# A change to a kernel

A Trainium2 kernel in Tile for eight cores. Each change is traced through the code before it is run; then its result is given, and at the end why.

## The reference

~~~python
import numpy as np
import jax
import jax.numpy as jnp
def _softmax(x, axis=-1):
    return jax.nn.softmax(x, axis=axis)
def _gelu(x):
    return jax.nn.gelu(x, approximate=True)
def _silu(x):
    return jax.nn.silu(x)
def _sigmoid(x):
    return jax.nn.sigmoid(x)
def _layernorm(x, axis=-1, eps=1e-05):
    m = jnp.mean(x, axis=axis, keepdims=True)
    v = jnp.var(x, axis=axis, keepdims=True)
    return (x - m) / jnp.sqrt(v + eps)
def _scatter_add(tgt, idx, src, axis=0):
    return tgt.at[idx].add(src)
def _segment_sum(src, seg, n):
    return jax.ops.segment_sum(src, seg, n)
kernel_name = 'mk_seq_preln_d1_jaxref_r8_f7ae14'
def setup_float32(seed: int=0):
    np.random.seed(seed)
    _w = jnp.asarray
    def _L0_attn_setup():
        import jax, jax.numpy as jnp
        import numpy as np
        DIM = 128
        HEADS = 16
        NEG = 10000000000.0
        def split_heads(v, heads):
            b, s, d = v.shape
            hd = d // heads
            v = v.reshape(b, s, hd, heads)
            return jnp.transpose(v, (0, 3, 1, 2))
        def merge_heads(v):
            b, h, s, hd = v.shape
            v = jnp.transpose(v, (0, 2, 3, 1))
            return v.reshape(b, s, h * hd)
        key = jax.random.key(0)
        kx, kq, kk, kv, ko = jax.random.split(key, 5)
        x = jax.random.normal(kx, (2, 256, DIM), dtype=jnp.float32)
        qw = 0.05 * jax.random.normal(kq, (DIM, DIM), dtype=jnp.float32)
        kw = 0.05 * jax.random.normal(kk, (DIM, DIM), dtype=jnp.float32)
        vw = 0.05 * jax.random.normal(kv, (DIM, DIM), dtype=jnp.float32)
        ow = 0.05 * jax.random.normal(ko, (DIM, DIM), dtype=jnp.float32)
        return {'x': x, 'qw': qw, 'kw': kw, 'vw': vw, 'ow': ow}
    _L0_attn_in = _L0_attn_setup()
    def _L0_ffn_setup():
        import jax, jax.numpy as jnp
        import numpy as np
        D_MODEL, D_FF, N_EXPERTS, TOP_K = (128, 512, 8, 2)
        B, S = (2, 256)
        key = jax.random.key(0)
        ks = jax.random.split(key, 7)
        scale = 0.02
        return {'x': jax.random.normal(ks[0], (B, S, D_MODEL), dtype=jnp.float32), 'W1': jax.random.normal(ks[1], (N_EXPERTS, D_MODEL, D_FF), dtype=jnp.float32) * scale, 'b1': jnp.zeros((N_EXPERTS, D_FF), dtype=jnp.float32), 'W2': jax.random.normal(ks[2], (N_EXPERTS, D_FF, D_MODEL), dtype=jnp.float32) * scale, 'b2': jnp.zeros((N_EXPERTS, D_MODEL), dtype=jnp.float32), 'Wg': jax.random.normal(ks[3], (D_MODEL, N_EXPERTS), dtype=jnp.float32) * scale, 'bg': jnp.zeros((N_EXPERTS,), dtype=jnp.float32)}
    _L0_ffn_in = _L0_ffn_setup()
    _d = {'L0_attn_x': _L0_attn_in['x'], 'L0_attn_qw': _L0_attn_in['qw'], 'L0_attn_kw': _L0_attn_in['kw'], 'L0_attn_vw': _L0_attn_in['vw'], 'L0_attn_ow': _L0_attn_in['ow'], 'L0_ffn_W1': _L0_ffn_in['W1'], 'L0_ffn_b1': _L0_ffn_in['b1'], 'L0_ffn_W2': _L0_ffn_in['W2'], 'L0_ffn_b2': _L0_ffn_in['b2'], 'L0_ffn_Wg': _L0_ffn_in['Wg'], 'L0_ffn_bg': _L0_ffn_in['bg']}
    _x0 = _d['L0_attn_x']
    _d['L0_attn_x'] = jax.random.normal(jax.random.fold_in(jax.random.key(0), 1), (4, 512, 128), dtype=_x0.dtype)
    del _x0
    return _d
def reference_float32(L0_attn_x, L0_attn_qw, L0_attn_kw, L0_attn_vw, L0_attn_ow, L0_ffn_W1, L0_ffn_b1, L0_ffn_W2, L0_ffn_b2, L0_ffn_Wg, L0_ffn_bg):
    def _L0_attn_ref(x, qw, kw, vw, ow):
        import jax, jax.numpy as jnp
        import numpy as np
        DIM = 128
        HEADS = 16
        NEG = 10000000000.0
        def split_heads(v, heads):
            b, s, d = v.shape
            hd = d // heads
            v = v.reshape(b, s, hd, heads)
            return jnp.transpose(v, (0, 3, 1, 2))
        def merge_heads(v):
            b, h, s, hd = v.shape
            v = jnp.transpose(v, (0, 2, 3, 1))
            return v.reshape(b, s, h * hd)
        b, s, d = x.shape
        Q = split_heads(x @ qw, HEADS)
        K = split_heads(x @ kw, HEADS)
        V = split_heads(x @ vw, HEADS)
        score = jnp.einsum('bhqd,bhkd->bhqk', Q, K) / jnp.sqrt(jnp.float32(d))
        causal = jnp.tril(jnp.ones((1, 1, s, s), dtype=score.dtype))
        score = score - NEG * (1.0 - causal)
        weights = jax.nn.softmax(score, axis=-1)
        attn = jnp.einsum('bhqk,bhkd->bhqd', weights, V)
        return merge_heads(attn) @ ow
    def _L0_ffn_ref(x, W1, b1, W2, b2, Wg, bg):
        import jax, jax.numpy as jnp
        import numpy as np
        D_MODEL, D_FF, N_EXPERTS, TOP_K = (128, 512, 8, 2)
        B, S = (2, 256)
        Bx, Sx, d = x.shape
        E = W1.shape[0]
        logits = jnp.einsum('bsd,de->bse', x, Wg) + bg
        topk_scores, topk_idx = jax.lax.top_k(logits, TOP_K)
        topk_scores = jax.nn.softmax(topk_scores, axis=-1)
        tokens = x.reshape(-1, d)
        idx_flat = topk_idx.reshape(-1, TOP_K)
        sc_flat = topk_scores.reshape(-1, TOP_K)
        comb = (jax.nn.one_hot(idx_flat, E, dtype=x.dtype) * sc_flat[..., None]).sum(axis=1)
        h = jnp.einsum('td,edf->etf', tokens, W1) + b1[:, None, :]
        even = (jnp.arange(E) % 2 == 0)[:, None, None]
        a = jnp.where(even, jax.nn.gelu(h, approximate=False), jax.nn.silu(h))
        y = jnp.einsum('etf,efd->etd', a, W2) + b2[:, None, :]
        out = jnp.einsum('te,etd->td', comb, y)
        return out.reshape(Bx, Sx, d)
    x = L0_attn_x
    x = x + _L0_attn_ref(_layernorm(x, axis=-1), L0_attn_qw, L0_attn_kw, L0_attn_vw, L0_attn_ow)
    x = x + _L0_ffn_ref(_layernorm(x, axis=-1), L0_ffn_W1, L0_ffn_b1, L0_ffn_W2, L0_ffn_b2, L0_ffn_Wg, L0_ffn_bg)
    return x
_drawn_inputs = setup_float32
def setup_float32(seed=0):
    import zlib
    import numpy as np
    out = dict(_drawn_inputs(seed))
    spreads = {'L0_ffn_b1': (0.0, 0.461), 'L0_ffn_b2': (0.0, 0.1), 'L0_ffn_bg': (0.0, 0.1)}
    factors = {'L0_attn_qw': 8.0, 'L0_attn_kw': 8.0}
    for name, (base, spread) in spreads.items():
        noise = np.random.default_rng([zlib.crc32(name.encode()), seed]).standard_normal(out[name].shape)
        drawn = base * np.exp(spread * noise) if base else spread * noise
        out[name] = jnp.asarray(drawn.astype(out[name].dtype))
    for name, factor in factors.items():
        out[name] = (out[name] * factor).astype(out[name].dtype)
    return out
def setup_inputs():
    return {k: jnp.asarray(v).astype(jnp.bfloat16) for k, v in setup_float32(0).items()}
def reference(**inputs):
    out = reference_float32(**{k: v.astype(jnp.float32) for k, v in inputs.items()})
    return jax.tree.map(lambda v: v.astype(jnp.bfloat16), out)
~~~

## The kernel

This version passes the check below.

~~~python
import contextlib
import numpy as np
import ml_dtypes
import concourse.bass as bass
from concourse import mybir
from concourse.libnrt import (
    PhysicalAddress,
    get_dma_mask_from_physical,
    logical_to_physical_core_id,
)
BF = mybir.dt.bfloat16
F32 = mybir.dt.float32
AF = mybir.ActivationFunctionType
OP = mybir.AluOpType
ET = mybir.EngineType
H, HD, E = 16, 8, 8
EPS = 1e-5
def bc(ap, dim, n):
    shape = list(ap.shape)
    shape[dim] = n
    return ap.broadcast_to(shape)
def input_shard_spec():
    return {"L0_attn_x": (("core_a", "core_b"), None, None)}
def _masks():
    m = np.zeros((2, 128, 64), dtype=np.float32)
    pk = np.arange(64)[:, None]
    pq = np.arange(64)[None, :]
    for own in range(2):
        for kp in range(2):
            keep = (2 * pk + kp) <= (2 * pq + own)
            m[own, kp * 64 : (kp + 1) * 64] = np.where(keep, 3.0e38, 0.0)
    return m.astype(ml_dtypes.bfloat16)
def _masks_q():
    m = np.zeros((2, 128, 2, 128), dtype=np.float32)
    pq = np.arange(128)[:, None]
    for own in range(2):
        for b in range(2):
            for kp in range(2):
                keep = 2 * (64 * b + np.arange(64)[None, :]) + kp <= 2 * pq + own
                m[own, :, b, kp * 64 : (kp + 1) * 64] = np.where(keep, 3.0e38, -3.0e38)
    return m.astype(ml_dtypes.bfloat16)
LO, HI = 1.0e-30, 1.0e30
def _head_mask():
    s = 1.0 / np.sqrt(np.float32(128.0))
    r = np.arange(128)
    m = np.zeros((128, 4), dtype=np.float32)
    m[r, (r % 32) // 8] = s
    return m
def kernel(tc, ins, outs):
    nc = tc.nc
    x = ins["L0_attn_x"]
    out = outs[0]
    mask_d = nc.inline_tensor(_masks(), name="mask_c")
    maskq_d = nc.inline_tensor(_masks_q(), name="maskq_c")
    ident_d = nc.inline_tensor(np.eye(128, dtype=np.float32).astype(ml_dtypes.bfloat16), name="ident_c")
    cst = np.zeros((128, 24), dtype=np.float32)
    cst[:, 0:8] = -np.arange(8, dtype=np.float32) * 2.0 ** -21
    cst[:, 8:16] = np.where(np.arange(8) % 2 == 0, 0.5, 0.25)
    cst[:, 16:20] = _head_mask()
    cst_d = nc.inline_tensor(cst, name="const_c")
    zero_d = nc.inline_tensor(np.zeros((1, 4104), dtype=ml_dtypes.bfloat16), name="zero_c")
    with contextlib.ExitStack() as es:
        sb = es.enter_context(tc.sbuf_pool(name="sb", bufs=1))
        ps = es.enter_context(tc.psum_pool(name="ps", bufs=3))
        pm = es.enter_context(tc.psum_pool(name="pm", bufs=2))
        _body(tc, nc, ins, x, out, (mask_d, maskq_d), ident_d, cst_d, zero_d, es, sb, ps, pm)
def _body(tc, nc, ins, x, out, masks_d, ident_d, cst_d, zero_d, es, sb, ps, pm):
    es.enter_context(tc.manual_schedule(engines={ET.PE, ET.Activation, ET.DVE, ET.Pool, ET.SP}))
    mask_d, maskq_d = masks_d
    V_, S_, G_, T_, Y_ = nc.vector, nc.scalar, nc.gpsimd, nc.tensor, nc.sync
    x_all = [sb.tile([128, 2, 128], BF, name=f"x_all{j}") for j in range(2)]
    xv = x[0].rearrange("(j p r) d -> j p r d", j=2, p=128, r=2)
    wk = sb.tile([128, 128], BF, name="wk")
    wq = sb.tile([128, 128], BF, name="wq")
    wv = sb.tile([128, 128], BF, name="wv")
    wo = sb.tile([128, 128], BF, name="wo")
    ident = sb.tile([128, 128], BF, name="ident")
    cg = sb.tile([128, 24], F32, name="cg")
    mask = sb.tile([128, 64], BF, name="mask")
    maskq = sb.tile([128, 256], BF, name="maskq")
    x_own = sb.tile([128, 2, 128], BF, name="x_own")
    w1 = sb.tile([128, E, 512], BF, name="w1")
    w1b = sb.tile([128, E, 512], BF, name="w1b")
    wg = sb.tile([128, 8], BF, name="wg")
    wgb = sb.tile([128, 8], BF, name="wgb")
    w2 = sb.tile([128, E, 4, 128], BF, name="w2")
    b2 = sb.tile([128, E, 128], BF, name="b2")
    w1v = ins["L0_ffn_W1"][:, :, :].rearrange("e d f -> d e f")
    hm = cg[:, 16:20]
    Y_.dma_start(out=x_all[0][:], in_=xv[0])
    S_.dma_start(out=x_all[1][:], in_=xv[1])
    G_.dma_start(out=ident[:], in_=ident_d[:])
    Y_.dma_start(out=wk[:], in_=ins["L0_attn_kw"][:, :])
    S_.dma_start(out=wq[:], in_=ins["L0_attn_qw"][:, :])
    G_.dma_start(out=cg[:], in_=cst_d[:])
    S_.preload_act_table_set("natural_log_exp_and_others")
    par64 = (T_.partition_id() % 2) * 64
    Y_.dma_start(out=wv[:], in_=ins["L0_attn_vw"][:, :])
    G_.dma_start(out=wg[1:128, :], in_=ins["L0_ffn_Wg"][1:128, :])
    G_.dma_start(out=wg[0:1, :], in_=ins["L0_ffn_bg"][:].rearrange("(o e) -> o e", o=1))
    G_.memset(wgb[0:1, :], 0.0)
    G_.dma_start(out=wgb[1:128, :], in_=bc(ins["L0_ffn_Wg"][0:1, :], 0, 127))
    par_s = Y_.partition_id() % 2
    Y_.dma_start(out=mask[:], in_=mask_d[bass.ds(par_s, 1)].rearrange("o p q -> (o p) q"))
    xo = x[0].rearrange("(j p r) d -> r p j d", j=2, p=128, r=2)
    def big(hlf):
        e4 = slice(1 - hlf, 8, 2)
        Y_.dma_start(out=w1[1:128, e4, :], in_=w1v[1:128, e4, :])
        Y_.dma_start(out=w1b[1:128, e4, :], in_=bc(w1v[0:1, e4, :], 0, 127))
    def late_loads():
        Y_.dma_start(out=b2[0:1], in_=ins["L0_ffn_b2"][:, :].rearrange("(o e) d -> o e d", o=1))
        Y_.dma_start(out=w1[0:1, :, :], in_=ins["L0_ffn_b1"][:, :].rearrange("(o e) f -> o e f", o=1))
        Y_.dma_start(out=w1b[0:1, :, :], in_=zero_d[:, 0:4096].rearrange("o (e f) -> o e f", e=8))
        big(0)
        Y_.dma_start(out=x_own[:], in_=xo[bass.ds(par_s, 1)].rearrange("o p j d -> (o p) j d"))
        Y_.dma_start(out=wo[:], in_=ins["L0_attn_ow"][:, :])
        big(1)
        Y_.dma_start(out=w2[:], in_=ins["L0_ffn_W2"][:, :, :].rearrange("e (p f) d -> p e f d", f=4))
        Y_.dma_start(out=maskq[:], in_=maskq_d[bass.ds(par_s, 1)].rearrange("o q b k -> (o q) (b k)"))
    warm = sb.tile([128, 512], BF, name="warm")
    KT = sb.tile([128, 4, 128], BF, name="KT")
    V = sb.tile([128, 4, H, 9], BF, name="V")
    P0 = [sb.tile([128, 4, 256], BF, name=f"P0_{r}") for r in range(4)]
    P1 = [sb.tile([128, 2, 512], BF, name=f"P1_{r}") for r in range(8)]
    G = sb.tile([128, 4, 2, 2, 128], BF, name="G")
    xn2 = [sb.tile([128, 128], BF, name=f"xn2_{j}") for j in range(2)]
    ones = sb.tile([128, 1], BF, name="ones")
    epsc = sb.tile([128, 1], F32, name="epsc")
    mh = sb.tile([128, 1], F32, name="mh")
    V_.memset(warm[:], 0.0)
    V_.memset(epsc[:], EPS)
    V_.memset(mh[:], -0.5)
    wps = ps.tile([128, 2, 512], F32, name="wps", tag="s")
    def dummy(n, cols=512):
        for _ in range(n):
            T_.matmul(wps[:, 0, 0:cols], warm[:, 0:128], warm[:, 0:cols], start=True, stop=True)
    dummy(4)
    for t in P0 + P1:
        V_.memset(t[:, :, 0:64], 0.0)
    V_.memset(V[:, :, :, 8:9], 1.0)
    for j in range(2):
        V_.memset(xn2[j][:, 0:1], 1.0)
    V_.memset(b2[:], 0.0)
    V_.memset(ones[:], 1.0)
    late_loads()
    xT = sb.tile([128, 4, 128], BF, name="xT")
    Qx = [sb.tile([128, 4, 128], BF, name=f"Qx{j}") for j in range(2)]
    wq_p = sb.tile([128, 128], BF, name="wqp")
    wk_p = sb.tile([128, 128], BF, name="wkp")
    wv_p = wv[:].rearrange("k (d h) -> k h d", h=H)
    mv = [sb.tile([128, 2, 2], F32, name=f"mv{j}") for j in range(2)]
    rs = [sb.tile([128, 2, 1], F32, name=f"rs{j}") for j in range(2)]
    xn = [sb.tile([128, 2, 128], BF, name=f"xn{j}") for j in range(2)]
    def stats(j):
        st = sb.tile([128, 2, 6], F32, name=f"st{j}")
        for r in range(2):
            V_.bn_stats(st[:, r, :], x_all[j][:, r, :])
        for r in range(2):
            V_.bn_aggr(mv[j][:, r, :], st[:, r, :])
        S_.activation(rs[j][:], mv[j][:, :, 1:2], AF.Ln, bias=epsc[:], scale=1.0)
        S_.activation(rs[j][:], rs[j][:], AF.Exp, scale=-0.5)
    def norm(j, r):
        V_.tensor_scalar(xn[j][:, r, :], x_all[j][:, r, :], mv[j][:, r, 0:1], rs[j][:, r, :], OP.subtract, OP.mult)
    def trans(j):
        pt_ = ps.tile([128, 2048], BF, name="pt", tag="s")
        pt = pt_[:, 0:256].rearrange("p (r q) -> p r q", r=2)
        for r in range(2):
            T_.transpose(pt[:, r, :], xn[j][:, r, :], ident[:])
        return pt
    def xt_evac(j, pt):
        V_.tensor_copy(
            xT[:, 2 * j : 2 * j + 2, :].rearrange("d b (r q) -> d r b q", r=2),
            pt.rearrange("d r (b q) -> d r b q", b=2),
        )
    def kq_mm(j):
        if j == 0:
            pk = pm.tile([128, 512], F32, name="pk", tag="m")[:]
            pq = pm.tile([128, 512], F32, name="pq", tag="m")[:]
        else:
            pkq = pm.tile([128, 512], F32, name="pkq", tag="m")
            pk, pq = pkq[:, 0:256], pkq[:, 256:384]
        T_.matmul(pk[:, 0:256], wk_p[:], xT[:, 2 * j : 2 * j + 2, :])
        T_.matmul(pq[:, 0:128], wq_p[:], xT[:, 2 * j : 2 * j + 2, bass.ds(par64, 64)])
        return pk, pq
    def k_evac(eng, j, pk):
        eng(KT[:, 2 * j : 2 * j + 2, :], pk[:, 0:256].rearrange("p (b k) -> p b k", b=2))
    def q_evac(j, pq, i0, n):
        V_.tensor_tensor(
            Qx[j][:, i0 : i0 + n, :],
            bc(pq[:, 0:128].unsqueeze(1), 1, n),
            bc(hm[:, i0 : i0 + n].unsqueeze(2), 2, 128),
            OP.mult,
        )
    def v_mm(j):
        pv = pm.tile([128, 2, 128], F32, name="pv", tag="m")
        for b in range(2):
            T_.matmul(pv[:, b, :], xT[:, 2 * j + b, :], wv_p)
        return pv
    def v_evac(j, pv):
        V_.tensor_copy(
            V[:, 2 * j : 2 * j + 2, :, 0:8].rearrange("k b h d -> k (b h) d"),
            pv[:].rearrange("k b (h d) -> k (b h) d", d=8),
        )
    attn = [sb.tile([128, 128], BF, name=f"attn{j}") for j in range(2)]
    rounds = [(0, gp, ip) for ip in range(2) for gp in range(2)] + [(1, gp, i) for i in range(4) for gp in range(2)]
    O = [None, None]
    m1 = mask[:].unsqueeze(1)
    def S1(dst, g, i, j, blk, q0):
        T_.matmul(
            dst,
            KT[32 * g : 32 * g + 32, blk, :],
            Qx[j][32 * g : 32 * g + 32, i, q0:128],
            start=True,
            stop=True,
            skip_group_check=True,
        )
    def S(r):
        j, _, ip = rounds[r]
        s = [ps.tile([128, 2, 512], F32, name="s", tag="s") for _ in range(2)]
        if j == 0:
            for i2 in range(2):
                for blk, c0, q0, n in ((0, 64, 0, 128), (1, 0, 64, 64)):
                    for g in range(4):
                        c = 192 * i2 + c0
                        S1(s[g // 2][:, g % 2, c : c + n], g, 2 * ip + i2, 0, blk, q0)
        else:
            for blk, c0, q0, n in ((3, 0, 64, 64), (2, 64, 0, 128), (0, 192, 0, 128), (1, 320, 0, 128)):
                for g in range(4):
                    S1(s[g // 2][:, g % 2, c0 : c0 + n], g, ip, 1, blk, q0)
        return s
    def ex(r, s):
        j = rounds[r][0]
        if j == 0:
            S_.activation(
                P0[r][:].rearrange("k (g i) c -> k g i c", g=2)[:, :, :, 64:256],
                s[:, :, 0:384].rearrange("k g (i c) -> k g i c", i=2),
                AF.Exp,
            )
        else:
            S_.activation(P1[r - 4][:, :, 64:512], s[:, :, 0:448], AF.Exp)
    def mk(r):
        t, n = (P0[r], 4) if r < 4 else (P1[r - 4], 2)
        dv = t[:, :, 64:192].rearrange("k h (s q) -> k h s q", s=2)
        V_.tensor_tensor(dv, dv, bc(bc(m1.unsqueeze(1), 1, n), 2, 2), OP.min)
    def PV(r):
        j, gp, ip = rounds[r]
        if O[j] is None:
            O[j] = pm.tile([128, H, 9], F32, name="O", tag="m")
        if j == 0:
            todo = [((2 * gp + gg) * 4 + 2 * ip + i2, P0[r][:, gg * 2 + i2, :], ((0, 128), (1, 0)))
                    for gg in range(2) for i2 in range(2)]
        else:
            todo = [((2 * gp + gg) * 4 + ip, P1[r - 4][:, gg, :], ((0, 256), (1, 384), (2, 128), (3, 0)))
                    for gg in range(2)]
        for hh, p, blks in todo:
            for n, (blk, c) in enumerate(blks):
                T_.matmul(O[j][:, hh, :], p[:, c : c + 128], V[:, blk, hh, :],
                          start=(n == 0), stop=(n == len(blks) - 1))
    rc = [sb.tile([128, H, 1], F32, name=f"rc{j}") for j in range(2)]
    def fin_a(j):
        V_.reciprocal(rc[j][:], O[j][:, :, 8:9])
    def fin_b(j):
        V_.tensor_tensor(
            attn[j][:].rearrange("q (d h) -> q h d", h=H), O[j][:, :, 0:8], bc(rc[j][:], 2, 8), OP.mult
        )
    x1 = [sb.tile([128, 128], F32, name=f"x1_{j}") for j in range(2)]
    xn2T = [sb.tile([128, 128], BF, name=f"xn2T{j}") for j in range(2)]
    comb = [sb.tile([128, 8], F32, name=f"comb{j}") for j in range(2)]
    atS = [sb.tile([128, 128], BF, name=f"atS{j}") for j in range(2)]
    mv2 = [sb.tile([128, 2], F32, name=f"mv2{j}") for j in range(2)]
    rs2 = [sb.tile([128, 1], F32, name=f"rs2{j}") for j in range(2)]
    def small(j, shape, dt, name):
        return pm.tile(shape, dt, name=name, tag="m")
    def mid_t(j):
        at = small(j, [128, 128], BF, "at")
        T_.transpose(at[:], attn[j][:], ident[:])
        V_.tensor_copy(atS[j][:], at[:])
    def mid_o(j):
        po = small(j, [128, 128], F32, "po")
        T_.matmul(po[:], atS[j][:], wo[:])
        V_.tensor_tensor(x1[j][:], po[:], x_own[:, j, :], OP.add)
        st = sb.tile([128, 6], F32, name=f"st2{j}")
        V_.bn_stats(st[:], x1[j][:])
        V_.bn_aggr(mv2[j][:], st[:])
        V_.tensor_scalar(rs2[j][:], mv2[j][:, 1:2], EPS, None, OP.add)
        G_.tensor_tensor(rs2[j][:], rs2[j][:], mh[:], OP.pow)
    def mid_n(j):
        V_.tensor_scalar(xn2[j][:, 1:128], x1[j][:, 1:128], mv2[j][:, 0:1], rs2[j][:], OP.subtract, OP.mult)
    def mid_x(j):
        xt = small(j, [128, 128], BF, "xt")
        T_.transpose(xt[:], xn2[j][:], ident[:])
        V_.tensor_copy(xn2T[j][:], xt[:])
    L = [sb.tile([128, 8], F32, name=f"L{j}") for j in range(2)]
    t8 = [sb.tile([128, 8], F32, name=f"t8{j}") for j in range(2)]
    gb = [sb.tile([128, 1], F32, name=f"gb{j}") for j in range(2)]
    th = [sb.tile([128, 8], F32, name=f"th{j}") for j in range(2)]
    gps = [None, None]
    def gate_mm(j):
        gps[j] = small(j, [128, 48], F32, "gp")
        T_.matmul(gps[j][:, 0:8], xn2T[j][:], wg[:])
    def gate_a(j):
        gp = gps[j]
        V_.tensor_tensor(L[j][:], gp[:, 0:8], cg[:, 0:8], OP.add)
        V_.max(t8[j][:], L[j][:])
        V_.tensor_scalar(gb[j][:], t8[j][:, 0:1], t8[j][:, 1:2], -0.5, OP.add, OP.mult)
    def gate_t(j):
        S_.activation(th[j][:], L[j][:], AF.Tanh, bias=gb[j][:], scale=1.0)
    def gate_b(j):
        c = sb.tile([128, 8], F32, name=f"cm{j}")
        G_.tensor_scalar(c[:], L[j][:], t8[j][:, 1:2], None, OP.is_ge)
        G_.tensor_tensor(c[:], c[:], cg[:, 8:16], OP.mult)
        u = sb.tile([128, 8], F32, name=f"cu{j}")
        G_.tensor_scalar(u[:], th[j][:], 1.0, None, OP.add)
        G_.tensor_tensor(comb[j][:], u[:], c[:], OP.mult)
    ok = [sb.tile([128, 2, H], BF, name=f"ok{j}") for j in range(2)]
    okc = sb.tile([128, 2 * H], BF, name="okc")
    cnt = sb.tile([1, 1], mybir.dt.int32, name="cnt")
    def ok_rows(j):
        r = rc[j][:].rearrange("q h o -> q (h o)")
        G_.tensor_scalar(ok[j][:, 0], r, 1.0 / HI, None, OP.is_gt)
        G_.tensor_scalar(ok[j][:, 1], r, 1.0 / LO, None, OP.is_lt)
        G_.tensor_tensor(okc[:, j * H : (j + 1) * H], ok[j][:, 0], ok[j][:, 1], OP.mult)
    def ok_count(dst):
        T_.matmul(dst, ones[:], okc[:], start=True, stop=True, skip_group_check=True)
        with nc.allow_low_precision(reason="a count of at most 4096"):
            V_.reduce_sum(out=cnt[:], in_=dst, axis=mybir.AxisListType.X)
    def attn_max(j):
        O[j] = pm.tile([128, H, 9], F32, name="O", tag="m")
        nb = 2 + 2 * j
        for hh in range(H):
            g, i = hh // 4, hh % 4
            sq = ps.tile([128, 2, 512], F32, name="sq", tag="s")[:, 0, 0 : nb * 128]
            T_.matmul(sq, Qx[j][32 * g : 32 * g + 32, i, :], KT[32 * g : 32 * g + 32, 0:nb, :])
            sm = sb.tile([128, 512], F32, name="sm", tag="sm", bufs=2)[:, 0 : nb * 128]
            n0 = 256 * j
            if j:
                V_.tensor_copy(sm[:, 0:n0], sq[:, 0:n0])
            V_.tensor_tensor(sm[:, n0 : n0 + 256], sq[:, n0 : n0 + 256], maskq[:], OP.min)
            mx = sb.tile([128, 1], F32, name="mx", tag="mx", bufs=2)
            V_.reduce_max(out=mx[:], in_=sm, axis=mybir.AxisListType.X)
            V_.tensor_scalar(mx[:], mx[:], -1.0, None, OP.mult)
            pr = sb.tile([128, 512], BF, name="pr", tag="pr", bufs=2)
            S_.activation(pr[:, 0 : nb * 128], sm, AF.Exp, bias=mx[:])
            pT = ps.tile([128, 2048], BF, name="pT", tag="s")
            for b in range(nb):
                T_.transpose(pT[:, b * 128 : (b + 1) * 128], pr[:, b * 128 : (b + 1) * 128], ident[:])
            pS = sb.tile([128, 512], BF, name="pS", tag="pS", bufs=2)
            V_.tensor_copy(pS[:, 0 : nb * 128], pT[:, 0 : nb * 128])
            for b in range(nb):
                T_.matmul(O[j][:, hh, :], pS[:, b * 128 : (b + 1) * 128], V[:, b, hh, :],
                          start=(b == 0), stop=(b == nb - 1))
    res = [sb.tile([128, 128], BF, name=f"res{j}") for j in range(2)]
    def h_new():
        return ps.tile([128, 2, 4, 128], F32, name="h", tag="s")
    def h1_mm(j, h, ei, e):
        for f in range(4):
            T_.matmul(h[:, ei, f, :], w1[:, e, f::4], xn2T[j][:])
    def h_mm(j, es_):
        h = h_new()
        for ei, e in enumerate(es_):
            h1_mm(j, h, ei, e)
        return h
    def gelu(h, k, n):
        a = sb.tile([128, n, 4, 128], BF, name="ag", tag=f"ag{n}", bufs=3)
        S_.activation(a[:], h[:, k : k + n], AF.Gelu)
        return a
    def tanh(h, k):
        t = sb.tile([128, 4, 128], BF, name="t", tag="t", bufs=4)
        S_.activation(t[:], h[:, k], AF.Tanh, scale=0.5)
        return t
    def silu(t, h, k):
        a = sb.tile([128, 4, 128], BF, name="as", tag="as", bufs=8)
        V_.scalar_tensor_tensor(a[:], t[:], 1.0, h[:, k], OP.add, OP.mult)
        return a
    def y_bank(j, es_, warmers=0):
        y = pm.tile([128, 4, 128], F32, name="y", tag="m")
        n, st = len(es_), (es_[1] - es_[0] if len(es_) > 1 else 1)
        sl = slice(es_[0], es_[-1] + 1, st)
        for _ in range(warmers):
            T_.matmul(y[:].rearrange("p e d -> p (e d)"), warm[:, 0:128], warm[:], start=True, stop=True)
        T_.matmul(y[:, 0:n, :], xn2T[j][:], b2[:, sl, :], start=True, stop=False, skip_group_check=True)
        return y
    def y_mm(y, a, e):
        for f in range(4):
            T_.matmul(y, a[:, f, :], w2[:, e, f, :], start=False, stop=(f == 3), skip_group_check=True)
    def y_acc(j, y, k, e, src, dst):
        if src is None:
            V_.tensor_scalar(dst[:], y[:, k, :], comb[j][:, e : e + 1], None, OP.mult)
        else:
            V_.scalar_tensor_tensor(dst[:], y[:, k, :], comb[j][:, e : e + 1], src[:], OP.mult, OP.add)
    prods = []
    def y_prod(j, y, es_):
        p = sb.tile([128, 4, 128], F32, name=f"p{len(prods)}")
        st = es_[1] - es_[0]
        cm = comb[j][:, es_[0] : es_[-1] + 1 : st]
        V_.tensor_tensor(p[:], y[:], bc(cm.unsqueeze(2), 2, 128), OP.mult)
        prods.append(p)
        return p
    def y_prod_act(j, y, es_):
        p = sb.tile([128, 4, 128], F32, name=f"p{len(prods)}")
        for k, e in enumerate(es_):
            S_.activation(p[:, k], y[:, k], AF.Copy, scale=comb[j][:, e : e + 1])
        prods.append(p)
        return p
    def sum0(a, b):
        G_.tensor_tensor(a[:], a[:], b[:], OP.add)
        G_.tensor_tensor(a[:, 0:2], a[:, 0:2], a[:, 2:4], OP.add)
        G_.tensor_tensor(b[:, 0], a[:, 0], x1[0][:], OP.add)
        G_.tensor_tensor(res[0][:], a[:, 1], b[:, 0], OP.add)
    def wsub(e, eng=G_):
        eng.tensor_tensor(w1[:, e, :], w1[:, e, :], w1b[:, e, :], OP.subtract)
    stats(0)
    G_.tensor_copy(wk_p[:].rearrange("k (h d) -> k h d", h=H), wk[:].rearrange("k (d h) -> k h d", h=H))
    G_.tensor_copy(wq_p[:].rearrange("k (h d) -> k h d", h=H), wq[:].rearrange("k (d h) -> k h d", h=H))
    G_.memset(G[:], 0.0)
    cc = es.enter_context(tc.collective(replica_groups=[list(range(8))], shared_outs=[G[:]], sems=2))
    G_.tensor_tensor(wg[:], wg[:], wgb[:], OP.subtract)
    for e in (1, 3, 5):
        wsub(e)
    stats(1)
    S_.preload_act_table_set("exp_and_others")
    norm(0, 0)
    norm(0, 1)
    pt0 = trans(0)
    norm(1, 0)
    xt_evac(0, pt0)
    dummy(1)
    pk0, pq0 = kq_mm(0)
    norm(1, 1)
    k_evac(S_.copy, 0, pk0)
    q_evac(0, pq0, 0, 2)
    pt1 = trans(1)
    s = {}
    s[0], s[1] = S(0)
    xt_evac(1, pt1)
    pv0 = v_mm(0)
    q_evac(0, pq0, 2, 2)
    ex(0, s[0])
    v_evac(0, pv0)
    pk1, pq1 = kq_mm(1)
    mk(0)
    ex(1, s[1])
    s[2], s[3] = S(2)
    PV(0)
    k_evac(V_.tensor_copy, 1, pk1)
    q_evac(1, pq1, 0, 2)
    mk(1)
    ex(2, s[2])
    ex(3, s[3])
    s[4], s[5] = S(4)
    PV(1)
    mk(2)
    PV(2)
    q_evac(1, pq1, 2, 2)
    mk(3)
    pv1 = v_mm(1)
    PV(3)
    fin_a(0)
    ok_rows(0)
    v_evac(1, pv1)
    ex(4, s[4])
    fin_b(0)
    mk(4)
    h0 = {}
    ex(5, s[5])
    s[6], s[7] = S(6)
    mid_t(0)
    PV(4)
    mk(5)
    ex(6, s[6])
    s[8], s[9] = S(8)
    mid_o(0)
    PV(5)
    mk(6)
    ex(7, s[7])
    PV(6)
    V_.tensor_scalar(b2[0:1, 1::2, :], b2[0:1, 1::2, :], 2.0, None, OP.mult)
    mk(7)
    wsub(7)
    wsub(4, V_)
    ex(8, s[8])
    s[10], s[11] = S(10)
    PV(7)
    mk(8)
    mid_n(0)
    ex(9, s[9])
    mid_x(0)
    mk(9)
    PV(8)
    wsub(6, V_)
    gate_mm(0)
    hA = h_mm(0, (1, 3))
    for e in (0, 2):
        wsub(e)
    ex(10, s[10])
    mk(10)
    gate_a(0)
    PV(9)
    hB = h_new()
    h1_mm(0, hB, 0, 5)
    PV(10)
    ex(11, s[11])
    mk(11)
    PV(11)
    h1_mm(0, hB, 1, 7)
    t1 = tanh(hA, 0)
    t3 = tanh(hA, 1)
    fin_a(1)
    fin_b(1)
    ok_rows(1)
    a1 = silu(t1, hA, 0)
    t5 = tanh(hB, 0)
    t7 = tanh(hB, 1)
    gate_t(0)
    gate_b(0)
    y0a = y_bank(0, (1, 3, 5, 7), 1)
    mid_t(1)
    a3 = silu(t3, hA, 1)
    hC = h_new()
    h1_mm(0, hC, 0, 0)
    mid_o(1)
    a5 = silu(t5, hB, 0)
    h1_mm(0, hC, 1, 2)
    a02 = gelu(hC, 0, 2)
    hD = h_mm(0, (4, 6))
    y_mm(y0a[:, 0], a1, 1)
    y_mm(y0a[:, 1], a3, 3)
    y_mm(y0a[:, 2], a5, 5)
    a7 = silu(t7, hB, 1)
    mid_n(1)
    a46 = gelu(hD, 0, 2)
    y_mm(y0a[:, 3], a7, 7)
    mid_x(1)
    p0a = y_prod_act(0, y0a, (1, 3, 5, 7))
    y0b = ps.tile([128, 2, 4, 128], F32, name="y0b", tag="s")
    T_.matmul(y0b[:, 0, 0:2], xn2T[0][:], b2[:, 0:4:2, :], start=True, stop=False, skip_group_check=True)
    y_mm(y0b[:, 0, 0], a02[:, 0], 0)
    y_mm(y0b[:, 0, 1], a02[:, 1], 2)
    p0b = sb.tile([128, 4, 128], F32, name="p0b")
    def prod2(k, e0):
        cm = comb[0][:, e0 : e0 + 3 : 2]
        V_.tensor_tensor(p0b[:, 2 * k : 2 * k + 2], y0b[:, k, 0:2], bc(cm.unsqueeze(2), 2, 128), OP.mult)
    h1A = h_mm(1, (1, 3))
    gate_mm(1)
    prod2(0, 0)
    ok_count(gps[1][0:1, 8:40])
    t1 = tanh(h1A, 0)
    gate_a(1)
    t3 = tanh(h1A, 1)
    gate_t(1)
    gate_b(1)
    T_.matmul(y0b[:, 1, 0:2], xn2T[0][:], b2[:, 4:8:2, :], start=True, stop=False, skip_group_check=True)
    y_mm(y0b[:, 1, 0], a46[:, 0], 4)
    y_mm(y0b[:, 1, 1], a46[:, 1], 6)
    h1B = h_mm(1, (5, 7))
    a1 = silu(t1, h1A, 0)
    prod2(1, 4)
    sum0(p0a, p0b)
    t5 = tanh(h1B, 0)
    t7 = tanh(h1B, 1)
    a3 = silu(t3, h1A, 1)
    h1C = h_mm(1, (0, 2))
    a5 = silu(t5, h1B, 0)
    a02 = gelu(h1C, 0, 2)
    y13 = y_bank(1, (1, 3))
    y_mm(y13[:, 0], a1, 1)
    y_mm(y13[:, 1], a3, 3)
    a7 = silu(t7, h1B, 1)
    h1D = h_mm(1, (4, 6))
    a4 = gelu(h1D, 0, 1)
    a6 = gelu(h1D, 1, 1)
    cA = [x1[1]] + [sb.tile([128, 128], F32, name=f"cA{k}") for k in range(5)]
    cB = [None] + [sb.tile([128, 128], F32, name=f"cB{k}") for k in range(3)]
    y_acc(1, y13, 0, 1, cA[0], cA[1])
    y_acc(1, y13, 1, 3, cB[0], cB[1])
    y57 = y_bank(1, (5, 7))
    y_mm(y57[:, 0], a5, 5)
    y_mm(y57[:, 1], a7, 7)
    y_acc(1, y57, 0, 5, cA[1], cA[2])
    y_acc(1, y57, 1, 7, cB[1], cB[2])
    def y_last(es_):
        y_ = ps.tile([128, 2, 512], F32, name=f"y1_{es_[0]}", tag="s")[:, 0, :]
        y = y_.rearrange("p (e d) -> p e d", e=4)
        n = len(es_)
        T_.matmul(y[:, 0:n], xn2T[1][:], b2[:, es_[0] : es_[-1] + 1 : 2, :], start=True, stop=False, skip_group_check=True)
        return y
    y02 = y_last((0, 2))
    y_mm(y02[:, 0], a02[:, 0], 0)
    y_mm(y02[:, 1], a02[:, 1], 2)
    y_acc(1, y02, 0, 0, cA[2], cA[3])
    y_acc(1, y02, 1, 2, cB[2], cB[3])
    y4 = y_last((4,))
    y_mm(y4[:, 0], a4[:, 0], 4)
    y6 = y_last((6,))
    y_mm(y6[:, 0], a6[:, 0], 6)
    y_acc(1, y4, 0, 4, cA[3], cA[4])
    V_.tensor_tensor(cA[5][:], cA[4][:], cB[3][:], OP.add)
    y_acc(1, y6, 0, 6, cA[5], res[1])
    n_ok = nc.values_load(cnt[0:1, 0:1], engines=[ET.PE, ET.Activation, ET.DVE, ET.Pool], min_val=0, max_val=4096)
    with tc.If(n_ok < 4096, preferred_fallthrough_block=False):
        for j in range(2):
            attn_max(j)
            fin_a(j)
            fin_b(j)
        for j in range(2):
            mid_t(j)
            mid_o(j)
            mid_n(j)
            mid_x(j)
            gate_mm(j)
            gate_a(j)
            gate_t(j)
            gate_b(j)
            acc = x1[j]
            for ep in range(4):
                es_ = (ep // 2 * 4 + ep % 2, ep // 2 * 4 + ep % 2 + 2)
                h = h_mm(j, es_)
                if es_[0] % 2:
                    a = [silu(tanh(h, k), h, k)[:] for k in range(2)]
                else:
                    ag = gelu(h, 0, 2)
                    a = [ag[:, k] for k in range(2)]
                y = y_bank(j, es_)
                for k in range(2):
                    y_mm(y[:, k], a[k], es_[k])
                for k in range(2):
                    d = res[j] if ep == 3 and k == 1 else sb.tile([128, 128], F32, name="fa", tag="fa", bufs=3)
                    y_acc(j, y, k, es_[k], acc, d)
                    acc = d
    for arm in tc.SwitchCoreId([ET.Pool], n=512):
        rank = arm.logical % 8
        tgt = logical_to_physical_core_id(arm.logical - rank, arm.node_id_4, trn_type="TRN2")
        dmask = get_dma_mask_from_physical(arm.pa.phys, tgt)
        engs = [k for k in range(16) if dmask >> k & 1][:8]
        dmask = sum(1 << k for k in engs)
        pa = PhysicalAddress.from_phys(tgt, node_id=arm.node_id_4)
        for j in range(2):
            cc.remote_dma(
                G[:, rank // 2, j, rank % 2, :],
                res[j][:],
                remote_sem=cc.sems[j],
                pid=pa.pnc,
                routing_id=pa.rid,
                dma_engine_mask=dmask,
            )
        if rank == 0:
            for j in range(2):
                cc.wait_inc(cc.sems[j], 64, acquire=[G[:, :, j, :, :]])
    ov = out[:, :, :].rearrange("b (j p r) d -> j p b r d", j=2, p=128, r=2)
    for j in range(2):
        Y_.dma_start(out=ov[j], in_=G[:, :, j, :, :])
~~~

## The check

Each version is built for the chip and then run in the instruction-level simulator with its race detector on. The run must end, and the outputs must be finite and agree with the reference within bounds. A version can fail by a data race, a semaphore race, a deadlock, NaN or inf, wrong values, a read of memory that it has not written, or a refusal by the build. The simulator fills memory that was never written with NaN and refuses most reads of bytes that still belong to an earlier tile. Tile gives a tile its slot at its first write; tiles of one tag take their slots in the order in which the code first writes them, while other ready work may be reordered; a deadlock over slots is found when the kernel is built.

## Change 1, to the kernel above

~~~diff
--- before.py
+++ after.py
@@ -646,6 +646,4 @@
         if rank == 0:
             for j in range(2):
                 cc.wait_inc(cc.sems[j], 64, acquire=[G[:, :, j, :, :]])
-    ov = out[:, :, :].rearrange("b (j p r) d -> j p b r d", j=2, p=128, r=2)
-    for j in range(2):
-        Y_.dma_start(out=ov[j], in_=G[:, :, j, :, :])
+    Y_.dma_start(out=out[:, :, :].rearrange("b t d -> (b t d)").rearrange("(p f) -> p f", p=128), in_=G[:].rearrange("p b j r d -> p (b j r d)"))
~~~

### Trace

1. The diff has one hunk, at the end of `_body`.
 - Removed: the view `ov` of `out` and the loop of two `Y_.dma_start(out=ov[j], in_=G[:, :, j, :, :])`.
 - Added: one `Y_.dma_start` whose destination is `out` flattened to `(b t d)` and cut as `(p f) -> p f` with `p=128`, and whose source is all of `G` viewed as `p (b j r d)`.
 - Touched: SBUF tile `G`, DRAM tensor `out`, the SP queue. No pool tag, PSUM bank or semaphore name changes.

2. Shapes. `G` is `[128, 4, 2, 2, 128]` in BF, so a row holds 4·2·2·128 = 2048 elements, or 4096 bytes. `out` has b = 4, t = j·p·r = 2·128·2 = 512 and d = 128, which is 262144 elements; over 128 that gives f = 2048. Both sides are `[128, 2048]`, so the element counts agree. Dtypes: the old DMAs moved the same BF tile to the same `out`, and neither end's dtype changes, so no cast is added.

3. Are the new operands legal? On the SBUF side the partition is dim 0 of `G` and the other four dims merge into one contiguous run inside the row, so no later dim steps partitions. On the DRAM side `out[:, :, :]` is the full tensor, dense in b, t, d, so merging all three and splitting again is a plain view. The outermost dim is 128 on both sides. By the Trainium skill's DMA page such a transfer is spread over 16 engines, with one descriptor moving one contiguous run; 4096-byte runs over 128 partitions are nowhere near the 65,535 limit. Nothing here invites a refusal.

4. Does the single DMA read `G` before the remote data arrives? The writes are `cc.remote_dma(G[:, rank // 2, j, rank % 2, :], res[j][:], remote_sem=cc.sems[j], ...)`. On rank 0, `cc.wait_inc(cc.sems[j], 64, acquire=[G[:, :, j, :, :]])` runs for j = 0 and j = 1. The two acquired regions together are the whole of `G`, and the new read overlaps both. Both acquires precede the DMA in the code, so Tile's dependency on the tile covers both. The earlier `G_.memset(G[:], 0.0)` has written every byte on every core, so no byte is unwritten either. The removed loop carried no explicit wait of its own. This suspicion closes at the two `acquire` lines.

5. Two DMAs to `out` became one; does its destination name an element twice? The flat view is a bijection onto 262144 elements, so each is written once and none is left out. No second DMA writes `out`. No overlap or race.

6. Does the data land at the right tokens? The layout of `G` follows from the loads: `xv = x[0].rearrange("(j p r) d -> j p r d", j=2, p=128, r=2)` and the own-row load `xo` with `r` picked by `par_s`. Token t = 256·j + 2·p + r, with p the partition. `res[j]` is `[128, 128]` with query p on its partitions, and goes to `G[:, rank // 2, j, rank % 2, :]`, so b = rank // 2 and r = rank % 2. The removed view `"b (j p r) d -> j p b r d"` stated exactly this.

7. The new destination by hand. Partition p of the view starts at flat element 2048·p, which is batch p // 32, tokens 16·(p % 32) to 16·(p % 32) + 15. The source at offset f is b = f // 512, j = (f // 256) % 2, r = (f // 128) % 2.
 - p = 0, f = 0 and 128: `out[0, 0]` and `out[0, 1]` receive b 0, tokens 0 and 1. These are right.
 - p = 0, f = 256: `out[0, 2]` receives b = 0, j = 1, r = 0, which is token 256. Wrong.
 - p = 0, f = 512: `out[0, 4]` receives batch 1, token 0. Wrong batch.
 - p = 64, f = 0: `out[2, 0]` receives batch 0, token 128. Wrong.
 - p = 127, f = 1920: `out[3, 511]` receives b = 3, j = 1, token 256 + 254 + 1 = 511. Right.

8. Could the permutation cancel? Only a handful of the 2048 rows map to themselves. The inputs are random normals with the residual `x` added, so distinct tokens differ by order one, far past any bf16 bound. No later line reorders `out`; this DMA is the last statement.

9. Weighing. Build, ordering and initialisation all close on printed lines. The permutation of step 7 is certain on every schedule and leaves finite values in wrong rows. The forecast is a completed run whose output disagrees with the reference: wrong values.

Verdict before the run: it gives wrong values (chance of passing: 2 in 100).

### Result

The version gave wrong values.

~~~text
AssertionError: relative error 1.408610e+00 > 2e-2
assert 1.4086103291068803 < 0.02
~~~

## Trying a fix

Step 7 found it: `(p f) -> p f` on `out` disagrees with the row order of `G`. The relative error 1.408610e+00, against 2e-2, is near the square root of two, as for mismatched rows. The repair must put `p` inside `b` and `j` in the single DMA.

~~~diff
--- before.py
+++ after.py
@@ -647,3 +647,3 @@
             for j in range(2):
                 cc.wait_inc(cc.sems[j], 64, acquire=[G[:, :, j, :, :]])
-    Y_.dma_start(out=out[:, :, :].rearrange("b t d -> (b t d)").rearrange("(p f) -> p f", p=128), in_=G[:].rearrange("p b j r d -> p (b j r d)"))
+    Y_.dma_start(out=out[:, :, :].rearrange("b t d -> (b t d)").rearrange("(c p f) -> p c f", p=128, f=256), in_=G[:].rearrange("p b j r d -> p (b j) (r d)"))
~~~

Flat element 65536·b + 32768·j + 256·p + 128·r + d now equals 32768·c + 256·p + f, with c = 2·b + j and f = 128·r + d. Both sides are [128, 8, 256], and each output element is named once. The read still covers both acquired regions. The new risk is a refusal of the three-dimensional view, but the split is regular and only adjacent dims merge, so this weighs little. Chance of passing: 95 in 100.

The patched version passed the check.

The pass confirms that one DMA with the corrected row order stores the right values and that the three-dimensional view builds; the patched version was not run on a chip. The patch cures the fault and adds no order beyond the change's single read of `G`. It gives up the single 4096-byte run per partition: `out` now takes eight runs of 512 bytes from each partition.

## Why change 1 failed

The deciding rule is the code's own token layout, which the loads through `xv` and `xo` set. A DMA pairs elements by position in its two views, so equal shapes and full coverage do not make the tokens agree.

Before the change, `ov` named b, j, p and r in the places where `G` holds them, and that protected the store. A chip would store the same permutation.

The trace in hindsight. Step 7 decided it, by carrying single elements through both flat views; its spot values recount correctly. Step 8's "Only a handful of the 2048 rows map to themselves" also holds. The piece (p, b, j, r) lands in flat row 16p + 4b + 2j + r instead of 512b + 256j + 2p + r, and these agree only when 7p = 127(2b + j), which gives exactly 4 rows.

The finite comparison failure fits steps 3 to 5, which found no build fault, unordered read or unwritten byte. Step 4 rests on the `acquire` regions for j = 0 and 1, which cover all of `G`; `cc.wait_inc` itself holds no engine, and the later read of `G` is what waits. The patched version keeps that single read and passed, and no second fault showed.

To carry over. When several DMAs through a rearranged view are merged into one flat copy, equal shapes and full coverage are not enough: carry a few (partition, offset) pairs through both views and compare the token each side means.
